# A change to a kernel

A Trainium2 kernel in raw Bass. Each change is traced through the code before it is run; then its result is given, and at the end why.

## The inputs

From the reference program:

~~~python
kernel_name = 'mk_perceiver_d2_seqx_r8_9f3bbb'
~~~

The reference program's inputs, by name, type and shape:

~~~text
x: float32 [8, 32, 256]
ctx_2048: float32 [8, 512, 256]
mask_BxSx4224_bf0: bool [8, 32, 528]
L0_xattn_ln_w: float32 [256]
L0_xattn_ln_b: float32 [256]
L0_xattn_wq: float32 [2048, 256]
L0_xattn_wq_scale: float32 []
L0_xattn_q_in_scale: float32 [256]
L0_xattn_wqx: float32 [2048, 256]
L0_xattn_wqx_scale: float32 []
L0_xattn_qx_in_scale: float32 [256]
L0_xattn_wk: float32 [1024, 256]
L0_xattn_wk_scale: float32 []
L0_xattn_k_in_scale: float32 [256]
L0_xattn_wv: float32 [1024, 256]
L0_xattn_wv_scale: float32 []
L0_xattn_v_in_scale: float32 [256]
L0_xattn_w_kv_x: float32 [2048, 256]
L0_xattn_qln_w: float32 [128]
L0_xattn_qln_b: float32 [128]
L0_xattn_kln_w: float32 [128]
L0_xattn_kln_b: float32 [128]
L0_xattn_qxln_w: float32 [128]
L0_xattn_qxln_b: float32 [128]
L0_xattn_kxln_w: float32 [128]
L0_xattn_kxln_b: float32 [128]
L0_xattn_wproj: float32 [256, 4096]
L0_xattn_proj_w_scale: float32 []
L0_xattn_proj_in_scale: float32 []
L0_xattn_proj_smooth: float32 [4096]
L0_attn_Wq: float32 [256, 256]
L0_attn_Wk: float32 [256, 256]
L0_attn_Wv: float32 [256, 256]
L0_attn_Wo: float32 [256, 256]
L0_ffn_w_router: float32 [2, 256]
L0_ffn_w_fc: float32 [2, 1024, 256]
L0_ffn_w_proj: float32 [2, 256, 1024]
L1_xattn_wq: float32 [256, 256]
L1_xattn_wk: float32 [256, 256]
L1_xattn_wv: float32 [256, 256]
L1_xattn_wo: float32 [256, 256]
L1_attn_x_q: float32 [1, 1, 256]
L1_attn_x_k: float32 [1, 1, 256]
L1_attn_x_v: float32 [1, 1, 256]
L1_attn_Wq: float32 [256, 256]
L1_attn_Wk: float32 [256, 256]
L1_attn_Wv: float32 [256, 256]
L1_attn_emb0: float32 [1, 1, 256]
L1_attn_emb1: float32 [1, 1, 256]
L1_ffn_router_weight: float32 [64, 256]
L1_ffn_gate_up_proj: float32 [64, 256, 192]
L1_ffn_down_proj: float32 [64, 96, 256]
~~~

## The kernel

This version passes the check below. Parts that the changes do not touch are left out, as marked.

~~~python
from contextlib import ExitStack
import concourse.bass as bass
from concourse import mybir
from concourse.alu_op_type import AluOpType as ALU
F32 = mybir.dt.float32
F32R = mybir.dt.float32r
BF16 = mybir.dt.bfloat16
I16 = mybir.dt.int16
I32 = mybir.dt.int32
ACT = mybir.ActivationFunctionType
X = mybir.AxisListType.X
P = 128
NB, S, D = 8, 32, 256
TB = P // S
NT = NB * S // P
CC = D // P
KV = 512
KT = KV // P
HD, NH, NG = 128, 16, 8
# ... lines 20 to 27 left out
SCHMITT = 0.001
ME, MI, MK, CAP = 64, 96, 8, 128
MC = ME * MI // P
SLOTS = 6
VEC = {}
# ... lines 33 to 39 left out
QX, K_, V_, Q_ = range(4)
# ... lines 41 to 43 left out
    def step(ins):
        done[0] += 1
        ins.then_inc(sem, 1)
        eng.wait_ge(sem, done[0])
    return step
def program(nc, A, out, stages):
    ctx = ExitStack()
    with ctx:
# ... lines 52 to 59 left out
        ctx_slots, ctx_slots_r = sb2("ctx_slots", [P, 4096])
# ... lines 61 to 67 left out
        work, work_r = sb2("work", [P, 5120])
# ... lines 69 to 72 left out
        part = sb("part", [P, NT, D])
# ... lines 74 to 79 left out
        ident = sb("ident", [P, P])
# ... lines 81 to 98 left out
        krs = sb("krs", [P, NB * KT * NG])
        ktmp = sb("ktmp", [P, NB * KT * NG])
# ... lines 101 to 112 left out
        ps = ctx.enter_context(nc.psum_tensor("ps", [P, 8, 512], F32))
# ... lines 114 to 135 left out
        cat_core, cat_x = qxT, qT
# ... lines 137 to 141 left out
        prob = work[:, 0:2048].rearrange("p (n o) -> p n o", n=4)
# ... lines 143 to 157 left out
        wpj = ctx_slots[:, 0:4096].rearrange("p (n o) -> p n o", o=D)
# ... lines 159 to 163 left out
        ctxN_all = [w16[:, :].rearrange("p (b k d) -> p b k d", b=TB, k=KT),
                    kvx[:, 0:4096].rearrange("p (b k d) -> p b k d", b=TB, k=KT)]
# ... lines 166 to 169 left out
        pDT = work[:, 2560:3584].rearrange("p (t k q) -> p t k q", t=NT, k=KT)
# ... lines 171 to 173 left out
        we = qx_r[:, 2048:3584].rearrange("p (w c o) -> p w c o", w=3, c=CC)
        emb = qx_r[:, 3584:4096].rearrange("p (w o) -> p w o", w=2)
        xx = work[:, 0:512].rearrange("p (n s) -> p n s", s=S)
        mix = work[:, 512:2048].rearrange("p (w c t) -> p w c t", w=3, c=CC)
        hold = work[:, 2048:3072]
# ... lines 179 to 188 stand in the diff
        w_parts = qo_r[:, :].rearrange("p (m n) -> p m n", m=2)[:, :, 0:(SLOTS - 1) * 768] \
            .rearrange("p m (n o) -> p m n o", o=768)
        w_parts5 = w16_r[:, 0:1536].rearrange("p (m o) -> p m o", m=2)
# ... lines 192 to 211 left out
        def vcol(name, c=0, n=1):
            at = VEC[name][0] + c
            return vec[:, at:at + n]
        ld_x, ld_vec, ld_wkx, ld_wqx, ld_wkv, ld_wq, ld_wp1, ld_wp2 = (
# ... lines 216 to 226 left out
        ct_high, tile_high, tile_low, wp_high, wp_low = (
            sem(n) for n in ("ct_high", "tile_high", "tile_low", "wp_high", "wp_low"))
        k_done, k_summed, k_rs = sem("k_done"), sem("k_summed"), sem("k_rs")
# ... lines 230 to 234 left out
        core_done, cat_y, cat_done = sem("core_done"), sem("cat_y"), sem("cat_done")
        half1_done, half1_copied, half2_done = sem("half1_done"), sem("half1_copied"), sem("half2_done")
        ld_norm_sel, sel_rounded, kt_done, kt_copied = sem("ld_norm_sel"), sem("sel_rounded"), sem("kt_done"), sem("kt_copied")
# ... lines 238 to 240 left out
        qb_high, qb_low, kb_high, kb_low, nb_high, nb_low, xt_high = (
            sem(n) for n in ("qb_high", "qb_low", "kb_high", "kb_low", "nb_high", "nb_low", "xt_high"))
# ... lines 243 to 254 left out
        e_mixed, eq_done, ev_exp, e_bits, ev_ready, es_done, es_shift, es_exp, e_blocks, eo_done = (
            sem("e_" + n) for n in ("mixed", "q_done", "v_exp", "bits", "v_ready", "s_done", "s_shift", "s_exp",
# ... lines 257 to 263 left out
        x_ready = sem("x_ready")
        block = ctx.enter_context(nc.Block())
        UNITS = [(w, T, j) for w, n in ((QX, 4), (K_, 2), (V_, 2), (Q_, 4)) for j in range(n) for T in range(NT)]
        NORMED = [u for u in UNITS if u[0] != V_]
        FILL = [("key", i) for i in range(32)] + [x for i in range(16) for x in (("qp", i), ("key", 32 + i))]
# ... lines 269 to 281 stand in the diff
                     ps[m * 32:(m + 1) * 32, B_BANKS[n], m * P:(m + 1) * P]) for m in range(4)]
        def normed_no(n):
            return NORMED.index(UNITS[n])
# ... lines 285 to 287 left out
        def _(sp):
# ... lines 289 to 291 left out
            sp.dma_start(ident[:, :], A["ident"]).then_inc(ld_vec, 16)
# ... lines 293 to 315 left out
            sp.dma_start(wproj, A["wproj"][:, 0:NH, :]).then_inc(ld_wp1, 16)
# ... lines 317 to 320 left out
            sp.dma_start(w8[0:NB * NG, :], A["norm_sel"]).then_inc(ld_norm_sel, 16)
            load_ctxT(10)
            sp.dma_start(kv_r[:, :], A["wb"]).then_inc(ld_wb, 16)
            sp.wait_ge(half1_done, 1)
            sp.dma_start(wproj, A["wproj"][:, NH:2 * NH, :]).then_inc(ld_wp2, 16)
# ... lines 326 to 334 left out
            sp.wait_ge(vx_done, NG)
# ... lines 336 to 351 left out
            sp.wait_ge(x_ready, stages)
# ... lines 353 to 355 left out
        def _(pool):
# ... lines 357 to 364 left out
            def tile_low_part(t):
                pool.wait_ge(tile_high, t + 1)
                at = ctxT[:, (t // KT) % 2, :, (t % KT) * P:(t % KT + 1) * P]
                nc.gpsimd.tensor_tensor(ctx_lo[:, (t // KT) % 2, :, (t % KT) * P:(t % KT + 1) * P], at,
                                        ctx_hi[:, t % 4, :, :], ALU.subtract).then_inc(tile_low, 1)
# ... lines 370 to 372 left out
                tiles_ahead(f, tile_low_part)
            for f in range(6, FIRST_FILL):
                tiles_ahead(f, tile_low_part)
# ... lines 376 to 382 stand in the diff
            def round_cat(n, dst):
                pool.wait_ge(cat_y, n + 1)
                step(nc.gpsimd.tensor_tensor(s32[:, n % 2, :], ybf[:, n % 2, :], tbf[:, n % 2, :], ALU.add))
                i0, i1 = s32[:, n % 2, :], tbf[:, n % 2, :]
                if dst.shape[1] == 4:
                    i0 = i0.rearrange("p (h t) -> p h t", h=4)
                    i1 = i1.rearrange("p (h t) -> p h t", h=4)
                else:
# ... lines 391 to 397 stand in the diff
                T, gp = n // 4, n % 4
                round_cat(n, cat_core[:, 4 * gp:4 * gp + 4, T * P:(T + 1) * P])
                for f in range(CORE_FILL[n], CORE_FILL[n + 1]):
                    tiles_ahead(f, tile_low_part)
            def values_low(b):
                pool.wait_ge(nb_high, b + 1)
                nc.gpsimd.tensor_tensor(ctxN_low[:, b % 2], ctxN[:, b % 2], ctxN_high[:, b % 2],
                                        ALU.subtract).then_inc(nb_low, 1)
            for b in range(NB):
                for p in range(4):
# ... lines 408 to 410 left out
                    nc.gpsimd.tensor_scalar(prob[:, p, :], prob[:, p, :], xinv[:, p:p + 1], None,
# ... lines 412 to 414 left out
            for g in range(NG):
# ... lines 416 to 418 left out
            def weights_low(n, i):
                pool.wait_ge(w_high, i * SLOTS + (n + 1))
                nc.gpsimd.tensor_tensor(w_part(1, n), slots[n], w_part(0, n), ALU.subtract).then_inc(w_low, 1)
# ... lines 422 to 430 left out
        def _(act):
            act.wait_ge(ld_vec, 16 * 2)
            for n in range(4):
                act.wait_ge(cn_done, n + 1)
                nc.scalar.activation(wc[:, 2 * n:2 * n + 2, :].rearrange("p g c -> p (g c)"), ps[:, n, :],
                                     ACT.Copy).then_inc(cn_copied, 1)
            act.wait_ge(h_turned, 1)
            for c in range(CC):
                nc.scalar.activation(hT[:, c, :], ps[:, 7, c * 256:(c + 1) * 256], ACT.Identity,
                                     bias=vcol("ln_b", c), scale=vcol("ln_w", c)).then_inc(h_copied, 1)
            for n in range(4):
                act.wait_ge(ct_done, n + 1)
                c, half = n // 2, n % 2
                nc.scalar.activation(wcT_hi[:, c, half * 512:(half + 1) * 512], ps[:, 4 + n % 2 if n < 2 else n - 2, :],
                                     ACT.Copy).then_inc(ct_high, 1)
            def tile_high_part(t):
                act.wait_ge(ld_ctxT[(t // KT) % 2], 16 * (t // KT // 2 + 1))
                if t >= 4:
                    act.wait_ge(k_done, 2 * (t - 3))
                nc.scalar.activation(ctx_hi[:, t % 4, :, :], ctxT[:, (t // KT) % 2, :, (t % KT) * P:(t % KT + 1) * P],
                                     ACT.Copy).then_inc(tile_high, 1)
            def weights_high_part(n):
# ... lines 453 to 461 left out
                for c in range(CC):
                    last = nc.scalar.activation(w_hi[w == Q_][:, n % 2, c], wt[:, c, j * 512:(j + 1) * 512], ACT.Copy,
                                                scale=vcol("sc_qx", w * CC + c))
                last.then_inc(wp_high, 1)
            def fill(f):
                tiles_ahead(f, tile_high_part)
                kind, i = FILL[f]
                if kind == "key":
                    act.wait_ge(k_done, i + 1)
                    b, k = i // 8, i % 8
                    for h in range(4):
                        col = kss[:, k // 2, b, (k % 2) * 4 + h:(k % 2) * 4 + h + 1]
                        at = ps[:, f % 2, h * HD:(h + 1) * HD]
                        last = nc.scalar.activation(at, at, ACT.Square, accum_out=col)
                    last.then_inc(k_summed, 1)
                else:
                    g, c = i // 2, i % 2
                    act.wait_ge(qp_done, i + 1)
                    dst = qp[:, c, :, g * 64:(g + 1) * 64].rearrange("p b (h s) -> p h b s", h=HQ)
                    nc.scalar.activation(dst, ps[:, f % 2, :].rearrange("p (h b s) -> p h b s", h=HQ, b=NB),
                                         ACT.Copy).then_inc(qp_copied, 1)
            for t in range(TILE_LEAD):
                tile_high_part(t)
            for f in range(6):
                fill(f)
            for n in range(2):
                weights_high_part(n)
            for f in range(6, FIRST_FILL):
                fill(f)
            act.wait_ge(rsc_ready, 1)
            def turned(m):
                w, T, j = NORMED[m]
                act.wait_ge(qn_turned, m + 1)
                dst, scale, bias = {QX: (qxT, axw[:, 0:1], axw[:, 1:2]),
                                    K_: (kT, vcol("kln_w"), vcol("kln_b")),
                                    Q_: (qT, vcol("qln_w"), vcol("qln_b"))}[w]
                nc.scalar.activation(dst[:, 4 * j:4 * j + 4, T * P:(T + 1) * P],
                                     ps[:, 6 + m % 2, :].rearrange("p (h t) -> p h t", h=4),
                                     ACT.Identity, bias=bias, scale=scale).then_inc(qn_copied, 1)
            m = 0
            for n, (w, T, j) in enumerate(UNITS):
                if n % 2 == 0 and 2 <= n // 2 + 1 < len(UNITS) // 2:
                    weights_high_part(n // 2 + 1)
                if w == V_:
                    act.wait_ge(proj_done, n + 1)
                    nc.scalar.activation(vv[:, T, j * 512:(j + 1) * 512], ps[:, 2 + n % 4, :], ACT.Copy,
                                         scale=vcol("ws", V_)).then_inc(v_copied, 1)
                if n >= 4 and UNITS[n - 4][0] != V_:
                    turned(m)
                    m += 1
# ... lines 512 to 525 stand in the diff
            def queries_high(b):
                if b == 0:
                    act.wait_ge(qp_copied, 16)
                    act.wait_ge(s_done, NT)
                if b >= 2:
                    act.wait_ge(xs_done, 4 * (b - 1))
                nc.scalar.activation(q_high[:, b % 2], qp[:, :, b, :], ACT.Copy).then_inc(qb_high, 1)
            def keys_high(b):
# ... lines 534 to 536 left out
                nc.scalar.activation(ctxT_high[:, b % 2], ctxT[:, b % 2], ACT.Copy).then_inc(kb_high, 1)
            def values_high(b):
                act.wait_ge(ld_ctxN[b % 2], 16 * (b // 2 + 1))
                nc.scalar.activation(ctxN_high[:, b % 2], ctxN[:, b % 2], ACT.Copy).then_inc(nb_high, 1)
            def turned_high(b, p):
                act.wait_ge(xt_done, 4 * b + p + 1)
# ... lines 543 to 549 stand in the diff
            nc.scalar.activation(w8_r[0:NB * NG, :], w8[0:NB * NG, :], ACT.Copy).then_inc(sel_rounded, 1)
            act.wait_ge(kt_done, 1)
            nc.scalar.activation(krT[0], ps[0:NB * NG, 4, :], ACT.Copy).then_inc(kt_copied, 1)
            def r_copy(b, p):
# ... lines 554 to 556 left out
                nc.scalar.activation(rsb[:, p % 2, :], ps[:, 4, :], ACT.Copy).then_inc(xr_copied, 1)
            def x_exp(b, p):
# ... lines 559 to 561 left out
                nc.scalar.activation(prob[:, p, :], ps[:, p, :], ACT.Exp, bias=xnm[:, p:p + 1], scale=SM,
                                     accum_out=xsum[:, p:p + 1]).then_inc(xs_exp, 1)
            def x_out(b):
                act.wait_ge(xo_done, b + 1)
                nc.scalar.activation(qp[:, 0, b, :], ps[:, 6, :], ACT.Copy).then_inc(xo_copied, 1)
# ... lines 567 to 592 left out
            for n in range(2):
                act.wait_ge(bq_done, n + 1)
                nc.scalar.activation(qkB[:, 0, 2 * n:2 * n + 2, :].rearrange("p j t -> p (j t)"), ps[:, n, :],
                                     ACT.Copy).then_inc(bq_copied, 1)
            for T in range(NT):
                act.wait_ge(bs_shift, T + 1)
                nc.scalar.activation(sB[:, T], sB[:, T], ACT.Exp, scale=AH ** -0.5).then_inc(bs_exp, 1)
                act.wait_ge(bv_done, T + 1)
                nc.scalar.activation(vB[:, T, :], ps[:, T, :], ACT.Copy).then_inc(bv_copied, 1)
# ... lines 602 to 611 left out
            for n in range(2 * FU):
# ... lines 613 to 615 left out
                nc.scalar.activation(halfC[:, n % 4, :], ps[:, n % 4, :], ACT.Copy, scale=0.5).then_inc(ch_half, 1)
                if n == 0:
                    act.wait_ge(cl_shift, 1)
                    nc.scalar.activation(c2[:, 1], c2[:, 0], ACT.Exp).then_inc(cl_exp, 1)
# ... lines 620 to 624 left out
            nc.scalar.activation(qD[:, :, :].rearrange("p c t -> p (c t)"), ps[:, 0, :], ACT.Copy).then_inc(dq_copied, 1)
            for T in range(NT):
                act.wait_ge(ds_max, T + 1)
                nc.scalar.activation(pD[:, T, :], ps[:, 3 + T, :], ACT.Exp, bias=xnm[:, T:T + 1], scale=D ** -0.5,
                                     accum_out=xsum[:, T:T + 1])
                nc.scalar.activation(pDn[:, T, :], ps[:, 5 - 4 * T, 0:S], ACT.Exp, bias=xnm[:, T:T + 1],
                                     scale=D ** -0.5, accum_out=xsum[:, 2 + T:3 + T]).then_inc(ds_exp, 1)
            act.wait_ge(dv_done, 1)
            nc.scalar.activation(vD[:, :, :].rearrange("p t o -> p (t o)"), ps[:, 2, :], ACT.Copy).then_inc(dv_copied, 1)
            for T in range(NT):
                act.wait_ge(dt_done, T + 1)
                nc.scalar.activation(pDT[:, T, :, :].rearrange("p k q -> p (k q)"), ps[:, 6 + T, :],
                                     ACT.Copy).then_inc(dt_copied, 1)
# ... lines 638 to 645 stand in the diff
                if not first:
                    act.wait_ge(dn_done, i * SLOTS + (n + 1 - SLOTS))
                nc.scalar.activation(w_part(0, n), slots[n], ACT.Copy).then_inc(w_high, 1)
# ... lines 649 to 655 stand in the diff
            act.wait_ge(fl_shift, 1)
            nc.scalar.activation(work[:, 0:128], work[:, 0:128], ACT.Exp).then_inc(fl_exp, 1)
            def hidden(n, i, first=False, split=True):
                act.wait_ge(gu_done, i * SLOTS + (n + 1))
# ... lines 660 to 667 left out
                nc.scalar.activation(hw_parts[:, 0, n % 3, :], hwF[:, n % 2, :], ACT.Copy).then_inc(hw_high, 1)
# ... lines 669 to 676 left out
        def _(dve):
            step = steps(dve, dve_step)
            def rsqrt(y, v, tmp, done=None):
                step(nc.vector.tensor_scalar(y.bitcast(I32), v.bitcast(I32), -0.5, float(0x5f3759df), ALU.mult, ALU.add))
                for i in range(3):
                    step(nc.vector.tensor_tensor(tmp, y, y, ALU.mult))
                    step(nc.vector.scalar_tensor_tensor(out=tmp, in0=tmp, scalar=-0.5, in1=v, op0=ALU.mult, op1=ALU.mult))
                    last = nc.vector.scalar_tensor_tensor(out=y, in0=tmp, scalar=1.5, in1=y, op0=ALU.add, op1=ALU.mult)
# ... lines 685 to 688 left out
            def layer_norm(n, src, dst):
# ... lines 690 to 695 left out
                nc.vector.tensor_scalar(ve[:, :], mv[:, :, 1], EPS, None, ALU.add).then_inc(ln_ve, 1)
# ... lines 697 to 713 left out
            for n in range(4):
                dve.wait_ge(ct_high, n + 1)
                c, half = n // 2, n % 2
                nc.vector.tensor_tensor(wcT_lo[c][:, half * 512:(half + 1) * 512], ps[:, 4 + n % 2 if n < 2 else n - 2, :],
                                        wcT_hi[:, c, half * 512:(half + 1) * 512], ALU.subtract).then_inc(ct_copied, 1)
# ... lines 719 to 730 left out
            nc.vector.tensor_tensor(work_r[:, 2048:4096], sq, tq, ALU.subtract).then_inc(xq_ready, 1)
# ... lines 732 to 774 left out
            for T in range(NT):
# ... lines 776 to 779 left out
                if T == 0:
                    dve.wait_ge(qn_turned, len(NORMED))
                step(nc.vector.tensor_reduce(m16, sv, X, ALU.max))
                nc.vector.tensor_tensor(pv, sv, m16.unsqueeze(2).broadcast_to([P, NH, S]),
                                        ALU.subtract).then_inc(s_shift, 1)
            for T in range(NT):
# ... lines 786 to 788 left out
                step(nc.vector.tensor_reduce(ssum[:, n16], pv, X, ALU.add))
                step(nc.vector.reciprocal(sinv[:, n16], ssum[:, n16]))
                step(nc.vector.tensor_tensor(pv, pv, sinv[:, n16].unsqueeze(2).broadcast_to([P, NH, S]), ALU.mult))
                for b in range(TB):
                    r = slice(b * S, (b + 1) * S)
                    last = nc.vector.transpose(ptb[r, T * NH:(T + 1) * NH, r], selfp[r, T, :]
                                               .rearrange("p (h t) -> p h t", h=NH))
                last.then_inc(s_blocks, 1)
            def clip_cat(n, src, scale, shape):
                if n >= 2:
                    dve.wait_ge(cat_done, n - 1)
                step(nc.vector.tensor_tensor(s32[:, n % 2, :].rearrange(*shape[:1], **shape[1]), src, scale, ALU.mult))
# ... lines 801 to 805 left out
            for n in range(8):
                T, gp = n // 4, n % 4
                dve.wait_ge(core_done, n + 1)
                clip_cat(n, ps[:, 4 + n % 4, :].rearrange("p (h t) -> p h t", h=4),
                         rsm[:, 4 * gp:4 * gp + 4].unsqueeze(2).broadcast_to([P, 4, P]),
                         ("p (h t) -> p h t", dict(h=4)))
            def queries_low(b):
                dve.wait_ge(qb_high, b + 1)
                nc.vector.tensor_tensor(q_low[:, :, b, :], qp[:, :, b, :], q_high[:, b % 2],
                                        ALU.subtract).then_inc(qb_low, 1)
            def keys_low(b):
# ... lines 817 to 828 stand in the diff
                dve.wait_ge(xs_exp, n + 1)
                nc.vector.reciprocal(xinv[:, n % 4:n % 4 + 1], xsum[:, n % 4:n % 4 + 1]).then_inc(xs_inv, 1)
            def turned_copy(n):
# ... lines 832 to 838 stand in the diff
                nc.vector.tensor_copy(qp[:, 1, b, :], ps[:, 7, :]).then_inc(xo_copied, 1)
            for b in range(NB):
                for p in range(4):
# ... lines 842 to 844 left out
                    step(nc.vector.tensor_tensor_reduce(out=ps[:, p, :], in0=ps[:, p, :], in1=rsb[:, p % 2, :],
                                                        scale=1.0, scalar=-3.0e38, op0=ALU.mult, op1=ALU.max,
# ... lines 847 to 849 left out
                    if b + 1 < NB and p == 0:
                        queries_low(b + 1)
# ... lines 852 to 854 left out
                        turned_copy(n - 4)
                    if b + 1 < NB and p == 0:
                        keys_low(b + 1)
# ... lines 858 to 867 stand in the diff
            x_out(NB - 1)
            for g in range(NG):
                dve.wait_ge(vx_done, g + 1)
                clip_cat(8 + g, ps[:, g % 4, :].rearrange("p (b h s) -> p h b s", b=NB, h=HQ),
                         rsm[:, NH + 2 * g:NH + 2 * g + 2].unsqueeze(2).unsqueeze(3).broadcast_to([P, HQ, NB, S]),
                         ("p (h b s) -> p h b s", dict(h=HQ, b=NB)))
            dve.wait_ge(half2_done, 1)
            for T in range(NT):
                step(nc.vector.tensor_tensor(part[:, T, :], part[:, T, :], ps[:, 6 + T, 0:D], ALU.add))
                last = nc.vector.scalar_tensor_tensor(out=x[:, T, :], in0=part[:, T, :], scalar=osc[:, 0:1],
                                                      in1=x[:, T, :], op0=ALU.mult, op1=ALU.add)
            last.then_inc(x_ready, 1)
            dve.wait_ge(x_ready, 1)
            def softmax_shift(scores, dst, rows, mask, done):
                m, n = dst.shape[1], dst.shape[2]
                step(nc.vector.tensor_tensor(dst, scores, mask.unsqueeze(1).unsqueeze(1).broadcast_to([P, m, n, S]),
                                             ALU.add))
                top = rows.rearrange("p (m n) -> p m n", m=m)
                step(nc.vector.tensor_reduce(top, dst, X, ALU.max))
                nc.vector.tensor_tensor(dst, dst, top.unsqueeze(3).broadcast_to([P, m, n, S]),
                                        ALU.subtract).then_inc(done, 1)
            def softmax_blocks(e, rows, inv, done):
                m, n = e.shape[1], e.shape[2]
                tot = rows.rearrange("p (m n) -> p m n", m=m)
                step(nc.vector.tensor_reduce(tot, e, X, ALU.add))
                step(nc.vector.reciprocal(inv, rows))
                step(nc.vector.tensor_tensor(e, e, inv.rearrange("p (m n) -> p m n", m=m).unsqueeze(3)
                                             .broadcast_to([P, m, n, S]), ALU.mult))
# ... lines 896 to 899 left out
            def add_to_x(src, n):
                for T in range(NT):
                    last = nc.vector.tensor_tensor(x[:, T, :], x[:, T, :], src[:, T * D:(T + 1) * D], ALU.add)
                last.then_inc(x_ready, 1)
                dve.wait_ge(x_ready, n)
# ... lines 905 to 911 left out
            for T in range(NT):
                dve.wait_ge(bs_done, T + 1)
                nc.vector.tensor_tensor(sB[:, T].rearrange("p (j m) t -> p m j t", m=4),
                                        ps[:, 4 * T:4 * T + 4, 0:4 * S].rearrange("p m (j t) -> p m j t", t=S),
                                        causal[:, :].unsqueeze(1).unsqueeze(1).broadcast_to([P, 4, 4, S]),
                                        ALU.add).then_inc(bs_read, 1)
# ... lines 918 to 920 left out
                nc.vector.tensor_tensor(sB[:, T], sB[:, T], top.unsqueeze(2).broadcast_to([P, NH, S]),
                                        ALU.subtract).then_inc(bs_shift, 1)
# ... lines 923 to 941 left out
            last.then_inc(x_ready, 1)
            dve.wait_ge(x_ready, 2)
# ... lines 944 to 949 left out
            nc.vector.tensor_tensor(lg, logits, top.unsqueeze(2).broadcast_to([P, NT, FE]),
                                    ALU.subtract).then_inc(cl_shift, 1)
# ... lines 952 to 966 left out
            for e, we_ in ((0, w0), (1, w1)):
                for T in range(NT):
                    last = nc.vector.scalar_tensor_tensor(out=x[:, T, :], in0=ps[:, 4 + e, T * D:(T + 1) * D],
                                                          scalar=we_[:, T:T + 1], in1=x[:, T, :],
                                                          op0=ALU.mult, op1=ALU.add)
                step(last)
            nc.vector.nop().then_inc(x_ready, 1)
# ... lines 974 to 976 left out
            for T in range(NT):
# ... lines 978 to 981 left out
                nc.vector.tensor_scalar(xnm[:, T:T + 1], xmx[:, T:T + 1], -(D ** -0.5), None, ALU.mult) \
                    .then_inc(ds_max, 1)
            for T in range(NT):
                dve.wait_ge(ds_exp, T + 1)
                for b in range(TB):
                    r = slice(b * S, (b + 1) * S)
                    last = nc.vector.transpose(ptb[r, T, r], pDn[r, T, :])
                last.then_inc(d_blocks, 1)
            step(nc.vector.tensor_tensor(xmx[:, 0:2], xsum[:, 0:2], xsum[:, 2:4], ALU.add))
            step(nc.vector.reciprocal(xinv[:, 0:2], xmx[:, 0:2]))
            dve.wait_ge(do_done, NT)
            for T in range(NT):
                nc.vector.tensor_scalar(oD[:, T, :], ps[:, 0, T * D:(T + 1) * D], xinv[:, T:T + 1], None,
                                        ALU.mult).then_inc(do_norm, 1)
            dve.wait_ge(dx_done, 1)
            add_to_x(ps[:, 2, :], 4)
            layer_norm(5, x, hn).then_inc(ln_out, 1)
            dve.wait_ge(h_copied, 2 + 4)
# ... lines 1000 to 1024 stand in the diff
            dve.wait_ge(es_exp, 1)
# ... lines 1026 to 1036 stand in the diff
                                    ALU.subtract).then_inc(h_low, 1)
            dve.wait_ge(fl_done, 1)
            logits = ps[:, 6, 0:NT * ME].rearrange("p (t e) -> p t e", t=NT)
            step(nc.vector.tensor_reduce(smx[:, 0:2], logits, X, ALU.max))
            nc.vector.tensor_tensor(prF, logits, smx[:, 0:2].unsqueeze(2).broadcast_to([P, NT, ME]),
                                    ALU.subtract).then_inc(fl_shift, 1)
            dve.wait_ge(fl_exp, 1)
            step(nc.vector.tensor_reduce(ssum[:, 0:2], prF, X, ALU.add))
            step(nc.vector.reciprocal(sinv[:, 0:2], ssum[:, 0:2]))
            step(nc.vector.tensor_tensor(prF, prF, sinv[:, 0:2].unsqueeze(2).broadcast_to([P, NT, ME]), ALU.mult))
# ... lines 1047 to 1053 left out
            step(nc.vector.tensor_reduce(ssum[:, 2:4], top8, X, ALU.add))
            step(nc.vector.reciprocal(sinv[:, 2:4], ssum[:, 2:4]))
# ... lines 1056 to 1070 left out
            nc.vector.tensor_tensor(wpB[0:ME, :], r1F[0:ME, :], midF[0:ME, :], ALU.subtract).then_inc(f_parts, 1)
            def hidden_low(n, i, first=False):
# ... lines 1073 to 1075 left out
                nc.vector.tensor_tensor(hw_parts[:, 1, n % 3, :], hwF[:, n % 2, :], hw_parts[:, 0, n % 3, :],
                                        ALU.subtract).then_inc(hw_low, 1)
            def weigh(n, i, first=False):
                at = i * SLOTS + (n + 1)
                dve.wait_ge(silu_done, at)
# ... lines 1081 to 1084 left out
                dve.wait_ge(t1_done, at)
                dve.wait_ge(wt_done, at)
# ... lines 1087 to 1102 left out
            last.then_inc(x_ready, 1)
        @block.tensor
        def _(pe):
# ... lines 1106 to 1130 left out
            def fill(f):
                if f >= 2:
                    kind, i = FILL[f - 2]
                    pe.wait_ge(k_summed if kind == "key" else qp_copied, i + 1)
                kind, i = FILL[f]
                if kind == "key":
                    b, k = i // 8, i % 8
                    pe.wait_ge(tile_low, i // 2 + 1)
                    cols = slice((k % 2) * 512, (k % 2 + 1) * 512)
                    for at, (tp, wp) in enumerate(PARTS):
                        for c in range(CC):
                            tile = ctx_lo[:, b % 2, c, (k // 2) * P:(k // 2 + 1) * P] if tp else ctx_hi[:, i // 2 % 4, c, :]
                            last = mm(ps[:, f % 2, :], tile, wcT_lo[c][:, cols] if wp else wcT_hi[:, c, cols],
                                      start=(at == 0 and c == 0), stop=(at == 2 and c == CC - 1))
                    last.then_inc(k_done, 1)
                else:
                    g, c = i // 2, i % 2
                    pe.wait_ge(qn_copied, 8)
                    mm(ps[:, f % 2, :], wc[:, g, c * P:(c + 1) * P], qxT[:, 2 * g:2 * g + 2, :], start=True,
                       stop=True).then_inc(qp_done, 1)
            pe.wait_ge(ct_copied, 4)
            pe.wait_ge(cn_copied, 4)
            for f in range(FIRST_FILL):
                fill(f)
            pe.wait_ge(xq_ready, 1)
            def turn_heads(m):
# ... lines 1157 to 1159 left out
                for h in range(4):
                    last = nc.tensor.transpose(ps[:, 6 + m % 2, h * P:(h + 1) * P], qn[:, m % 4, h * HD:(h + 1) * HD],
                                               ident[:, :])
                last.then_inc(qn_turned, 1)
            m = 0
            for n, (w, T, j) in enumerate(UNITS):
# ... lines 1166 to 1178 left out
                if n >= 4 and UNITS[n - 4][0] != V_:
                    turn_heads(m)
                    m += 1
# ... lines 1182 to 1190 stand in the diff
            for T in range(NT):
                for h in range(NH):
                    for b in range(TB):
                        tok = slice(T * P + b * S, T * P + (b + 1) * S)
# ... lines 1195 to 1201 stand in the diff
                if gp == 0:
                    pe.wait_ge(s_blocks, T + 1)
                if n >= 4:
                    pe.wait_ge(cat_y, n - 3)
                for i in range(2):
                    g = 2 * gp + i
                    last = mm(ps[:, 4 + n % 4, i * 256:(i + 1) * 256], vv[:, T, g * HD:(g + 1) * HD],
                              ptb[:, T * NH + 2 * g:T * NH + 2 * g + 2, :], start=True, stop=True)
                last.then_inc(core_done, 1)
                for f in range(CORE_FILL[n], CORE_FILL[n + 1]):
                    fill(f)
            def project(h, cat, done=None):
                for T in range(NT):
                    last = mm(ps[:, 6 + T, 0:D], cat[:, h, T * P:(T + 1) * P], wproj[:, h, :],
                              start=(h == 0), stop=(h == NH - 1))
                if h == NH - 1:
                    last.then_inc(done, 1)
# ... lines 1219 to 1222 left out
            def x_scores(b, p):
# ... lines 1224 to 1226 left out
                for c in range(CC):
                    queries = (q_high[:, b % 2, c, p * P:(p + 1) * P], q_low[:, c, b, p * P:(p + 1) * P])
                    keys = (ctxT_high[:, b % 2, c, :], ctx_lo[:, b % 2, c, :])
                    for at, (qpart, kpart) in enumerate(PARTS):
                        last = mm(ps[:, p, :], queries[qpart], keys[kpart], start=(c == 0 and at == 0),
                                  stop=(c == CC - 1 and at == 2))
                last.then_inc(xs_done, 1)
            def x_norms(b, p):
                n = 4 * b + p
                if n:
                    pe.wait_ge(xr_copied, n)
                mm(ps[:, 4, :], norm_sel[:, n, :], krT[0], start=True, stop=False)
                mm(ps[:, 4, :], norm_sel[:, n, :], krT[1], start=False, stop=True).then_inc(xr_done, 1)
# ... lines 1240 to 1249 stand in the diff
                pe.wait_ge(xt_copied, 4 * (b + 1))
                pe.wait_ge(nb_low, b + 1)
                if b:
                    pe.wait_ge(xo_copied, 2 * b)
                for c in range(CC):
                    for k in range(KT):
                        values = [v[:, b % 2, k, c * P:(c + 1) * P] for v in (ctxN_high, ctxN_low)]
                        for at, (vpart, ppart) in enumerate(PARTS):
# ... lines 1258 to 1263 stand in the diff
                if b == 1:
# ... lines 1265 to 1290 stand in the diff
            x_outputs(NB - 1)
            pe.wait_ge(xo_copied, 2 * NB)
            pe.wait_ge(ld_masks, 16 * 5)
            pe.wait_ge(ld_wp2, 16)
            for g in range(NG + 3):
                if g < NG:
# ... lines 1297 to 1302 left out
                if g >= 3:
                    pe.wait_ge(cat_done, 8 + g - 2)
                    if g == 3:
                        pe.wait_ge(xo_copied, 2 * NB)
                    for h in (2 * (g - 3), 2 * (g - 3) + 1):
                        project(h, cat_x, half2_done)
            def turn(src, bank, done):
                for c in range(CC):
                    for T in range(NT):
                        last = nc.tensor.transpose(ps[:, bank, c * 256 + T * P:c * 256 + (T + 1) * P],
                                                   src[:, T, c * P:(c + 1) * P], ident[:, :])
# ... lines 1314 to 1320 left out
            def tokens(bank, src, wt, done):
                for T in range(NT):
                    for c in range(CC):
                        last = mm(ps[:, bank, T * D:(T + 1) * D], src[:, c, T * P:(T + 1) * P], wt[:, c, :],
                                  start=(c == 0), stop=(c == CC - 1))
                last.then_inc(done, 1)
# ... lines 1327 to 1395 left out
            for T in range(NT):
# ... lines 1397 to 1401 left out
                for b in range(TB):
                    tok = slice(T * P + b * S, T * P + (b + 1) * S)
# ... lines 1404 to 1407 left out
            tokens(2, hT, wd[:, 2], dv_done)
            for T in range(NT):
                pe.wait_ge(ds_exp, T + 1)
                for k in range(KT):
                    last = nc.tensor.transpose(ps[:, 6 + T, k * P:(k + 1) * P], pD[:, T, k * P:(k + 1) * P], ident[:, :])
                last.then_inc(dt_done, 1)
            pe.wait_ge(dv_copied, 1)
            for T in range(NT):
# ... lines 1416 to 1419 left out
                mm(ps[:, 0, T * D:(T + 1) * D], ptb[:, T, :], vD[:, T, :], start=True, stop=False, skip_group_check=True)
                for k in range(KT):
                    for b in range(TB):
                        last = mm(ps[b * S:(b + 1) * S, 0, T * D:(T + 1) * D], pDT[:, T, k, b * S:(b + 1) * S],
                                  ctxN_all[T][:, b, k, :], start=False, stop=(k == KT - 1),
                                  tile_position=(0, b * S), skip_group_check=True)
                last.then_inc(do_done, 1)
            pe.wait_ge(do_norm, 2)
            turn(oD, 1, dot_done)
            pe.wait_ge(dot_copied, 1)
# ... lines 1430 to 1441 stand in the diff
                    for b in range(TB):
                        tok = slice(T * P + b * S, T * P + (b + 1) * S)
                        last = mm(ps[b * S:(b + 1) * S, 3 + m, T * 64 + j * S:T * 64 + (j + 1) * S],
                                  bits[m * RB:(m + 1) * RB, 0, j, tok], bits[m * RB:(m + 1) * RB, 1, j, tok],
# ... lines 1446 to 1448 left out
            pe.wait_ge(ev_ready, 1)
            for T in range(NT):
                for h in range(RH):
                    m, j = h % 2, h // 2
                    last = mm(ps[:, 5, T * D + h * RB:T * D + (h + 1) * RB], ptb[:, m * 4 + T * 2 + j, :],
                              vE[:, T, h * RB:(h + 1) * RB], start=True, stop=True)
# ... lines 1455 to 1462 left out
            def gate_up(n, i):
                pe.wait_ge(w_low, i * SLOTS + (n + 1))
                for half in range(2):
                    for at, (wp, hp) in enumerate(PARTS):
# ... lines 1467 to 1483 left out
            def token_weights(n, i):
                at = i * SLOTS + n
# ... lines 1486 to 1496 left out
            def step(n, i, first=False, last_turn=False):
                if not (last_turn and n + 2 >= SLOTS):
                    m, j = (n + 2) % SLOTS, i + (n + 2) // SLOTS
                    pe.wait_ge(hw_done, i * SLOTS + (n + 1))
                    gate_up(m, j)
                    token_weights(m, j)
                down(n, i, first=first and n == 0, last_one=last_turn and n == SLOTS - 1)
# ... lines 1504 to 1581 left out
~~~

## The check

Each version is built for the chip and then run in the instruction-level simulator with its race detector on. The run must end, and the outputs must be finite and agree with the reference within bounds. A version can fail by a data race, a semaphore race, a deadlock, NaN or inf, wrong values, a read of memory that it has not written, or a refusal by the build. The simulator fills memory that was never written with NaN and refuses most reads of bytes that still belong to an earlier tile. The race detector takes semaphore waits and drains, with what follows from them, as order. Queue order serves between TensorE's matmuls and transposes, except in the row-tile case below; on another engine it does not order a compute instruction's write after an earlier compute instruction's read, whatever the distance. It also counts as data races, when nothing orders them, two engines on one PSUM bank and 32-partition quadrant, reads included; two matmuls from different row tiles of one tiling mode into one bank and quadrant; and two Pool instructions in which different Q7 cores both read or both write the same 16 partitions, the cores being counted from each operand's start partition. A wait on an engine's compute instruction covers its earlier compute instructions. Most reads of SBUF or PSUM bytes last written under another tensor's name are refused, padding included.

## Change 1, to the kernel above

~~~diff
--- before.py
+++ after.py
@@ -179,10 +179,11 @@
         seen = work[:, 3072:4096]
         bits = work[:, 4096:4608].bitcast(BF16).rearrange("p (w j t) -> p w j t", w=2, j=2)
         bitf = work[:, 0:1024]
-        vE = work[:, 1024:1536].rearrange("p (t o) -> p t o", t=NT)
-        sE = work[:, 1536:1792].rearrange("p (m n t) -> p m n t", m=2, t=S)
+        vE = work[:, 1536:2048].rearrange("p (t o) -> p t o", t=NT)
+        sE = work[:, 1024:1280].rearrange("p (m n t) -> p m n t", m=2, t=S)
         y1 = work[:, 2048:2560].rearrange("p (t o) -> p t o", t=NT)
-        y0 = work[:, 2560:3072].rearrange("p (t o) -> p t o", t=NT)
+        xe = work[:, 4608:5120].rearrange("p (t o) -> p t o", t=NT)
+        e10 = ktmp[:, 0:D]
         sel = kv_r[:, 0:3072].bitcast(I16)
         sel_bf = kv_r[:, 0:3072].bitcast(BF16)
         slots = [kvx[:, n * 768:(n + 1) * 768] for n in range(SLOTS)]
@@ -269,13 +270,15 @@
         FILL += [("key", i) for i in range(48, 8 * NB)]
         FIRST_FILL = 10
         AFTER = [FIRST_FILL + 2 * (n + 1) for n in range(len(UNITS))]
-        CORE_FILL = [AFTER[-1] + 10 + n for n in (0, 1, 2, 3, 4, 6, 8, 10, 12)]
+        CORE_FILL = [AFTER[-1] + 12 + n for n in (0, 1, 2, 3, 4, 5, 6, 8, 10)]
         TILE_LEAD = 3
         def tiles_ahead(f, split):
             kind, i = FILL[f]
             if kind == "key" and i % 2 == 0 and i // 2 + TILE_LEAD < NB * KT:
                 split(i // 2 + TILE_LEAD)
         B_BANKS = (2, 3, 4, 5, 6, 7, 2, 3)
+        def turn_bank(n):
+            return 5 if n < 4 * (NB - 1) else n % 4
         def diagonal(n):
             T, j = n // 4, n % 4
             return [(atBT[m * 32:(m + 1) * 32, j, T * P:(T + 1) * P],
@@ -376,7 +379,7 @@
             for n in range(len(UNITS)):
                 for f in range(AFTER[n] - 2, AFTER[n]):
                     tiles_ahead(f, tile_low_part)
-            for f in range(AFTER[-1], AFTER[-1] + 2):
+            for f in range(AFTER[-1], AFTER[-1] + 4):
                 tiles_ahead(f, tile_low_part)
             pool.wait_ge(proj_done, len(UNITS))
             nc.gpsimd.memset(w8[:, :], 0.0).then_inc(ptb_zero, 1)
@@ -391,7 +394,7 @@
                     i0 = i0.rearrange("p (h t) -> p h t", h=2)
                     i1 = i1.rearrange("p (h t) -> p h t", h=2)
                 nc.gpsimd.tensor_tensor(dst, i0, i1, ALU.subtract).then_inc(cat_done, 1)
-            for f in range(AFTER[-1] + 2, CORE_FILL[0]):
+            for f in range(AFTER[-1] + 4, CORE_FILL[0]):
                 tiles_ahead(f, tile_low_part)
             pool.wait_ge(qp_done, 16)
             for n in range(8):
@@ -512,14 +515,17 @@
                 for f in range(AFTER[n] - 2, AFTER[n]):
                     fill(f)
             while m < len(NORMED):
+                if m == len(NORMED) - 2:
+                    for f in range(AFTER[-1], AFTER[-1] + 2):
+                        fill(f)
                 turned(m)
                 m += 1
-            for f in range(AFTER[-1], AFTER[-1] + 2):
+            for f in range(AFTER[-1] + 2, AFTER[-1] + 4):
                 fill(f)
             for T in range(NT):
                 act.wait_ge(s_shift, T + 1)
                 nc.scalar.activation(selfp[:, T, :], selfp[:, T, :], ACT.Exp, scale=SM).then_inc(s_exp, 1)
-                for f in range(AFTER[-1] + 2 + 4 * T, AFTER[-1] + 6 + 4 * T):
+                for f in range(AFTER[-1] + 4 + 4 * T, AFTER[-1] + 8 + 4 * T):
                     fill(f)
             for f in range(AFTER[-1] + 10, len(FILL)):
                 fill(f)
@@ -543,7 +549,8 @@
                 if b:
                     act.wait_ge(xo_done, b)
                 nc.scalar.activation(pT_parts[0][:, :, p * P:(p + 1) * P],
-                                     ps[:, 5, :].rearrange("p (k q) -> p k q", k=KT), ACT.Copy).then_inc(xt_high, 1)
+                                     ps[:, turn_bank(4 * b + p), :].rearrange("p (k q) -> p k q", k=KT),
+                                     ACT.Copy).then_inc(xt_high, 1)
             queries_high(0)
             keys_high(0)
             act.wait_ge(ld_norm_sel, 16)
@@ -638,8 +645,8 @@
             act.wait_ge(dot_done, 1)
             nc.scalar.activation(oDT[:, :, :].rearrange("p c t -> p (c t)"), ps[:, 1, :], ACT.Copy).then_inc(dot_copied, 1)
             copy_h(4)
-            act.wait_ge(eq_done, 3)
-            nc.scalar.activation(vE[:, :, :].rearrange("p t o -> p (t o)"), ps[:, 2, :], ACT.Exp, scale=-1.0) \
+            act.wait_ge(eq_done, 1)
+            nc.scalar.activation(vE[:, :, :].rearrange("p t o -> p (t o)"), ps[:, 2, :], ACT.Tanh, scale=0.5) \
                 .then_inc(ev_exp, 1)
             def weights_high(n, i, first=False):
                 act.wait_ge(ld_slot[n], (i + 1) * 16)
@@ -649,7 +656,7 @@
             for n in range(3):
                 weights_high(n, 0, first=True)
             act.wait_ge(es_shift, 1)
-            nc.scalar.activation(work[:, 1536:1792], work[:, 1536:1792], ACT.Exp).then_inc(es_exp, 1)
+            nc.scalar.activation(work[:, 1024:1280], work[:, 1024:1280], ACT.Exp).then_inc(es_exp, 1)
             copy_h(5)
             act.wait_ge(h_copied, 2 + 5)
             nc.scalar.activation(hT_parts[:, 0, :, :], hT[:, :, :], ACT.Copy).then_inc(h_high, 1)
@@ -817,12 +824,15 @@
                 dve.wait_ge(kb_high, b + 1)
                 nc.vector.tensor_tensor(ctx_lo[:, b % 2], ctxT[:, b % 2], ctxT_high[:, b % 2],
                                         ALU.subtract).then_inc(kb_low, 1)
-            queries_low(0)
-            keys_low(0)
             dve.wait_ge(k_summed, 8 * NB)
             kv = kss[:, :, :, :].rearrange("p k b g -> p (k b g)")
             step(nc.vector.tensor_scalar(kv, kv, 1.0 / HD, EPS, ALU.mult, ALU.add))
             rsqrt(krs[:, :], kv, ktmp[:, :], k_rs)
+            queries_low(0)
+            keys_low(0)
+            dve.wait_ge(half1_done, 1)
+            for T in range(NT):
+                nc.vector.tensor_copy(part[:, T, :], ps[:, 6 + T, 0:D]).then_inc(half1_copied, 1)
             dve.wait_ge(kt_copied, 1)
             nc.vector.tensor_tensor(krT[1], ps[0:NB * NG, 4, :], krT[0], ALU.subtract).then_inc(kt_copied, 1)
             def sum_inverse(n):
@@ -832,7 +842,7 @@
                 p = n % 4
                 dve.wait_ge(xt_high, n + 1)
                 nc.vector.tensor_tensor(pT_parts[1][:, :, p * P:(p + 1) * P],
-                                        ps[:, 5, :].rearrange("p (k q) -> p k q", k=KT),
+                                        ps[:, turn_bank(n), :].rearrange("p (k q) -> p k q", k=KT),
                                         pT_parts[0][:, :, p * P:(p + 1) * P], ALU.subtract).then_inc(xt_copied, 1)
             def x_out(b):
                 dve.wait_ge(xo_done, b + 1)
@@ -858,10 +868,6 @@
                     if p:
                         sum_inverse(n - 1)
                 sum_inverse(4 * b + 3)
-                if b == 0:
-                    dve.wait_ge(half1_done, 1)
-                    for T in range(NT):
-                        nc.vector.tensor_copy(part[:, T, :], ps[:, 6 + T, 0:D]).then_inc(half1_copied, 1)
             x_out(NB - 2)
             for p in range(4):
                 turned_copy(4 * (NB - 1) + p)
@@ -1000,25 +1006,28 @@
             hv = hT[:, :, :].rearrange("p c (b s) -> p (c b) s", s=S)
             nc.vector.tensor_scalar(xx[:, :, 0:1], hv[:, :, 0:1], -1.0, None, ALU.mult)
             step(nc.vector.tensor_tensor(xx[:, :, 1:S], hv[:, :, 0:S - 1], hv[:, :, 1:S], ALU.subtract))
-            for w in range(3):
+            for w in (2, 0, 1):
                 for c in range(CC):
                     last = nc.vector.scalar_tensor_tensor(out=mix[:, w, c, :], in0=work[:, c * 256:(c + 1) * 256],
                                                           scalar=vcol("xmix", w * CC + c), in1=hT[:, c, :],
                                                           op0=ALU.mult, op1=ALU.add)
                 last.then_inc(e_mixed, 1)
-            dve.wait_ge(eq_done, 3)
+            nc.vector.tensor_tensor(xe, x[:, :, :], emb[:, 0, :].unsqueeze(1).broadcast_to([P, NT, D]), ALU.add)
+            nc.vector.tensor_tensor(e10, emb[:, 1, :], emb[:, 0, :], ALU.subtract)
+            nc.vector.memset(hold.rearrange("p (n s) -> p n s", s=S)[:, :, 0:1], 0.0)
             for w in range(2):
-                nc.vector.tensor_scalar(hold[:, w * 512:(w + 1) * 512], ps[:, w, :], -SCHMITT, None, ALU.is_ge)
-                last = nc.vector.tensor_scalar(seen[:, w * 512:(w + 1) * 512], ps[:, w, :], SCHMITT, None, ALU.is_gt)
-            step(last)
-            step(nc.vector.memset(hold.rearrange("p (n s) -> p n s", s=S)[:, :, 0:1], 0.0))
-            step(nc.vector.tensor_tensor_scan(bitf, hold, seen, 0.0, ALU.min, ALU.max))
-            nc.vector.tensor_scalar(bits.rearrange("p w j t -> p (w j t)"), bitf, 2.0, -1.0, ALU.mult,
-                                    ALU.add).then_inc(e_bits, 1)
+                dve.wait_ge(eq_done, 2 + w)
+                at = slice(w * 512, (w + 1) * 512)
+                nc.vector.tensor_scalar(hold[:, at].rearrange("p (n s) -> p n s", s=S)[:, :, 1:S],
+                                        ps[:, w, :].rearrange("p (n s) -> p n s", s=S)[:, :, 1:S], -SCHMITT, None,
+                                        ALU.is_ge)
+                step(nc.vector.tensor_scalar(seen[:, at], ps[:, w, :], SCHMITT, None, ALU.is_gt))
+                step(nc.vector.tensor_tensor_scan(bitf[:, at], hold[:, at], seen[:, at], 0.0, ALU.min, ALU.max))
+                nc.vector.tensor_scalar(bits[:, w, :, :].rearrange("p j t -> p (j t)"), bitf[:, at], 2.0, -1.0,
+                                        ALU.mult, ALU.add).then_inc(e_bits, 1)
             dve.wait_ge(ev_exp, 1)
             vf = vE[:, :, :].rearrange("p t o -> p (t o)")
-            step(nc.vector.tensor_scalar(vf, vf, 1.0, None, ALU.add))
-            nc.vector.reciprocal(vf, vf).then_inc(ev_ready, 1)
+            nc.vector.tensor_scalar(vf, vf, 0.5, 0.5, ALU.mult, ALU.add).then_inc(ev_ready, 1)
             dve.wait_ge(es_done, 1)
             softmax_shift(ps[:, 3:5, 0:128].rearrange("p m (n t) -> p m n t", t=S), sE, smx[:, 0:8], causal[:, :],
                           es_shift)
@@ -1026,11 +1035,9 @@
             softmax_blocks(sE, ssum[:, 0:8], sinv[:, 0:8], e_blocks)
             dve.wait_ge(eo_done, 1)
             xo = ps[:, 5, :].rearrange("p (t o) -> p t o", t=NT)
-            step(nc.vector.tensor_scalar(y0, xo, -1.0, 1.0, ALU.mult, ALU.add))
-            nc.vector.tensor_tensor(y0, y0, emb[:, 0, :].unsqueeze(1).broadcast_to([P, NT, D]), ALU.mult)
-            step(nc.vector.tensor_tensor(y1, xo, emb[:, 1, :].unsqueeze(1).broadcast_to([P, NT, D]), ALU.mult))
-            step(nc.vector.tensor_tensor(y1, y1, y0, ALU.add))
-            add_to_x(y1.rearrange("p t o -> p (t o)"), 5)
+            step(nc.vector.tensor_tensor(y1, xo, e10.unsqueeze(1).broadcast_to([P, NT, D]), ALU.mult))
+            nc.vector.tensor_tensor(x[:, :, :], xe, y1, ALU.add).then_inc(x_ready, 1)
+            dve.wait_ge(x_ready, 5)
             layer_norm(6, x, hn).then_inc(ln_out, 1)
             dve.wait_ge(h_high, 1)
             nc.vector.tensor_tensor(hT_parts[:, 1, :, :], hT[:, :, :], hT_parts[:, 0, :, :],
@@ -1182,9 +1189,12 @@
                 for f in range(AFTER[n] - 2, AFTER[n]):
                     fill(f)
             while m < len(NORMED):
+                if m == len(NORMED) - 2:
+                    for f in range(AFTER[-1], AFTER[-1] + 2):
+                        fill(f)
                 turn_heads(m)
                 m += 1
-            for f in range(AFTER[-1], AFTER[-1] + 2):
+            for f in range(AFTER[-1] + 2, AFTER[-1] + 4):
                 fill(f)
             pe.wait_ge(qn_copied, len(NORMED))
             pe.wait_ge(v_copied, 4)
@@ -1195,7 +1205,7 @@
                         last = mm(ps[b * S:(b + 1) * S, 2 + T, h * S:(h + 1) * S], qT[:, h, tok], kT[:, h // HQ, tok],
                                   start=True, stop=True, tile_position=(0, b * S))
                 last.then_inc(s_done, 1)
-            for f in range(AFTER[-1] + 2, AFTER[-1] + 10):
+            for f in range(AFTER[-1] + 4, AFTER[-1] + 12):
                 fill(f)
             for n in range(8):
                 T, gp = n // 4, n % 4
@@ -1240,10 +1250,10 @@
             def x_turn(b, p):
                 n = 4 * b + p
                 pe.wait_ge(xs_norm, n + 1)
-                if n:
+                if 0 < n < 4 * (NB - 1):
                     pe.wait_ge(xt_copied, n)
                 for k in range(KT):
-                    last = nc.tensor.transpose(ps[:, 5, k * P:(k + 1) * P], prob[:, p, k * P:(k + 1) * P],
+                    last = nc.tensor.transpose(ps[:, turn_bank(n), k * P:(k + 1) * P], prob[:, p, k * P:(k + 1) * P],
                                                ident[:, :])
                 last.then_inc(xt_done, 1)
             def x_outputs(b):
@@ -1258,6 +1268,15 @@
                             last = mm(ps[:, 6 + c, :], values[vpart], pT_parts[ppart][:, k, :],
                                       start=(k == 0 and at == 0), stop=(k == KT - 1 and at == 2))
                 last.then_inc(xo_done, 1)
+            pe.wait_ge(ld_wp1, 16)
+            pe.wait_ge(cat_done, 8)
+            for h in range(NH):
+                project(h, cat_core, half1_done)
+            pe.wait_ge(k_rs, 1)
+            for k in range(KT):
+                last = nc.tensor.transpose(ps[0:NB * NG, 4, k * P:(k + 1) * P],
+                                           krs[:, k * NB * NG:(k + 1) * NB * NG], ident[:, :])
+            last.then_inc(kt_done, 1)
             for b in range(NB):
                 pe.wait_ge(qb_low, b + 1)
                 pe.wait_ge(kb_low, b + 1)
@@ -1265,26 +1284,14 @@
                     pe.wait_ge(half1_copied, 2)
                 for p in range(4):
                     x_scores(b, p)
+                    if b == 0 and p == 0:
+                        pe.wait_ge(kt_copied, 2)
+                        pe.wait_ge(sel_rounded, 1)
+                    x_norms(b, p)
+                    if b > 1 and p == 0:
+                        x_outputs(b - 2)
                     if b:
-                        x_norms(b, p)
-                        if b > 1 and p == 0:
-                            x_outputs(b - 2)
                         x_turn(b - 1, p)
-                if b:
-                    continue
-                pe.wait_ge(ld_wp1, 16)
-                pe.wait_ge(cat_done, 8)
-                for h in range(NH):
-                    project(h, cat_core, half1_done)
-                pe.wait_ge(k_rs, 1)
-                for k in range(KT):
-                    last = nc.tensor.transpose(ps[0:NB * NG, 4, k * P:(k + 1) * P],
-                                               krs[:, k * NB * NG:(k + 1) * NB * NG], ident[:, :])
-                last.then_inc(kt_done, 1)
-                pe.wait_ge(kt_copied, 2)
-                pe.wait_ge(sel_rounded, 1)
-                for p in range(4):
-                    x_norms(0, p)
             x_outputs(NB - 2)
             for p in range(4):
                 x_turn(NB - 1, p)
@@ -1430,12 +1437,12 @@
             tokens(2, oDT, wd[:, 3], dx_done)
             turn_h(4, hn, 7)
             pe.wait_ge(e_mixed, 1)
+            tokens(2, mix[:, 2], we[:, 2], eq_done)
+            pe.wait_ge(e_mixed, 2)
             features(0, we[:, 0], mix[:, 0], (0, 1), eq_done)
-            pe.wait_ge(e_mixed, 2)
+            pe.wait_ge(e_mixed, 3)
             features(1, we[:, 1], mix[:, 1], (0, 1), eq_done)
-            pe.wait_ge(e_mixed, 3)
-            tokens(2, mix[:, 2], we[:, 2], eq_done)
-            pe.wait_ge(e_bits, 1)
+            pe.wait_ge(e_bits, 2)
             for T in range(NT):
                 for h in range(RH):
                     m, j = h % 2, h // 2
~~~

### Trace

1. The hunks, in order.
- Layout: `vE` moves to work 1536:2048 and `sE` to 1024:1280. `y0` goes, `xe` takes work 4608:5120, and `e10` takes `ktmp[:, 0:D]`.
- Schedule: `CORE_FILL` now starts at `AFTER[-1] + 12`. `turn_bank(n)` is new: bank 5, or n % 4 for the last batch.
- Pool: the two `tiles_ahead` ranges split at `AFTER[-1] + 4`, not + 2.
- Act fills: two fills move inside the `turned` loop, the next range is + 2 to + 4, and the T loop covers + 4 + 4T to + 8 + 4T.
- Act `turned_high`: uses `turn_bank`.
- Act E stage: Exp becomes Tanh after `eq_done` 1, and the Exp slice of work moves with `sE`.
- DVE: `queries_low(0)` and `keys_low(0)` come after `rsqrt`, and the `part` copies come before the krT subtract.
- DVE E stage: mix order 2, 0, 1, per-half scans, two `e_bits` increments, `xe` and `e10`.
- PE: the same fill moves, `x_turn` banks, half-1 projection and krs transposes ahead of the batch loop, E order changed, `e_bits` wait of 2.

2. The fill counts by hand. `FILL` has 32 keys, then 16 pairs (32 entries), then keys 48 to 63 (16 entries), so len is 80. `UNITS` has (4+2+2+4)·2 = 24 entries, so `AFTER[-1]` = 10 + 48 = 58. The new `CORE_FILL` is 70, 71, 72, 73, 74, 75, 76, 78, 80, which ends at len(FILL).

3. The PE sequence after the units. Fills 58 and 59 come before `turn_heads(18)` (`NORMED` has 20 entries, so len - 2 = 18). Then `range(AFTER[-1] + 2, AFTER[-1] + 4)` gives 60 and 61, and `range(AFTER[-1] + 4, AFTER[-1] + 12)` gives 62 to 69. The core loop runs 70 to 79. Each f appears once.

4. Pool's sequence: up to `AFTER[-1] + 4` gives 58 to 61, up to `CORE_FILL[0]` gives 62 to 69, then the core loop gives 70 to 79. Each appears once, as on PE.

5. Does Act match? Before `turned(18)` it does 58 and 59; then 60 and 61. The T loop at T = 0 does 62 to 65, and at T = 1 does 66 to 69. The next line is printed as unchanged context: `for f in range(AFTER[-1] + 10, len(FILL)):` then `fill(f)`. That is 68 to 79. In the old text the T loop ended at 58 + 2 + 8 = 68, so + 10 joined exactly. In the new text it ends at 70, so Act runs fills 68 and 69 twice, in the order 68, 69, 68, 69, 70. The hunk prints these lines whole, so no unseen line alters the range.

6. What the repeated fill(68) does. `FILL[68]` is ("key", 52). `tiles_ahead` sees i even and 26 + 3 = 29 < 32, so `tile_high_part(29)` runs again. It waits `k_done` ≥ 2·26 = 52, which is already met, and rewrites `ctx_hi[:, 1]` with a second `tile_high` increment. Pool's `tile_low_part(29)` waits only `tile_high` ≥ 30, which the first copy supplies. So Pool may read `ctx_hi[:, 1]` while Act writes it again, and no wait on Act's second copy names `tile_low`.

7. The PSUM side of the repeat. `act.wait_ge(k_done, i + 1)` asks for 53, met long ago. Four Squares then read and write `ps[:, 0, ...]` in place a second time, and overwrite `kss` columns for key 52 with sums of fourth powers. Meanwhile PE's fill(70) is due for the same bank: f % 2 = 0. Its guard is `pe.wait_ge(k_summed ..., i + 1)` with `FILL[68]`, that is 53, supplied by the first fill(68). It also waits `tile_low` ≥ 28, already allowed by earlier tiles. Does any other wait hold fill(70) until after Act's second pass?

8. fill(70) follows the core matmuls of n = 0, which wait `s_blocks` ≥ 1. That hangs on `s_exp` ≥ 1, raised by Act before fills 62 to 65. Nothing printed between asks for a later Act increment than `k_summed` 53. Some of DVE's lines before it are left out, but the bank-0 guard inside fill is the only printed tie, and the second pass adds increments that PE never awaits before fill(70). Thus PE's write of bank 0 and Act's second read and write of bank 0 are unordered in both directions: Act's `k_done` ≥ 53 does not wait for fill(70)'s increment, 55. The same holds for bank 1 with fill(69) and fill(71). The Trainium skill's PSUM page says that two engines on one bank and quadrant at once are a collision.

9. Does the repeat hang anything first? Act's waits in the second pass are all met. `k_summed` ends at 66 rather than 64, and no printed wait needs equality, so nothing stalls. DVE's `k_summed` ≥ 64 is met after only 62 distinct keys, so `kss` may still be written while DVE scales it: a further race, and wrong norms too.

10. Remaining places: `x_turn` banks. The last batch writes banks 0 to 3 after `xs_norm` ≥ n + 1 and without `xt_copied`. `xs_norm` n + 1 follows the Exp that emptied that bank into `prob` p, so the new bank is free. The first `x_turn` needs no copy wait. This closes on `pe.wait_ge(xs_norm, n + 1)`.

11. The E stage. `vE` at 1536:2048 lies on mix w = 2, read by `tokens(2, mix[:, 2], ...)`, and Act waits its `eq_done` 1 before writing. bitf 0:512 lies on `xx`, whose last readers are the w = 1 mixes on DVE; the `step` on `seen` covers them before the scan. bitf 512:1024 lies on mix w = 0, and the second scan comes after `eq_done` 3. `sE` at 1024:1280 lies on mix w = 1, done by `eq_done` 3. Since 0.5·tanh(x/2) + 0.5 is the sigmoid, the values agree.

12. The moved projection. PE waits `ld_wp1` and `cat_done` 8, then krs by `k_rs`. DVE reaches `half1_copied` after `queries_low(0)` and `keys_low(0)`, which depend on Act's `queries_high(0)` and `keys_high(0)`. Act waits there on `qp_copied` 16 and `s_done`, neither of which needs the projection. No cycle appears in the printed lines.

13. Weighing. The fault of steps 5 to 8 is certain on every schedule, since no semaphore separates Act's repeated fills 68 and 69 from PE's fills 70 and 71. It comes well before the E stage. Wrong key norms would follow, but the race detector should speak first. The forecast is a data race on PSUM banks 0 and 1 or on `ctx_hi`.

Verdict before the run: it fails with a data race (chance of passing: 3 in 100).

### Result

The version failed with a data race.

~~~text
RaceCondition: Single-core race (core 0)
READ(ctx_slots) without proper synchronization with prior op WRITE(ctx_slots_r) which is Pool instruction #39, but this READ is only synchronized with Pool instructions through #36.
Prior Instruction I-276 :  PL TensorTensor wait:S[tile_high]>=30 out=[dt.float32r@ctx_slots_r_set+1152:[[4096, 128], [512, 2], [1, 128]]] in=[dt.float32@ctx_slots_set+1152:[[4096, 128], [512, 2], [1, 128]], dt.float32r@work_r_set+4352:[[5120, 128], [1, 256]]] op=AluOpType.subtract  update:S[tile_low]++1
Current Instruction I-999 : ACT Activation wait:S[k_done]>=52 out=[dt.float32r@work_r_set+4352:[[5120, 128], [1, 256]]] in=[dt.float32@ctx_slots_set+1152:[[4096, 128], [512, 2], [1, 128]], 0, 1, 0] func=ActivationFunctionType.Copy  update:S[tile_high]++1
~~~

## Trying a fix

Steps 5 and 6 found it. I-276 is Pool's `tile_low_part(29)` (`tile_high` >= 30), and I-999 is Act's repeated `tile_high_part(29)` (`k_done` >= 52). The message shows the clash at `ctx_slots` +1152, where Pool's output replaces the tile. Act's final fill range must start at + 12.

~~~diff
--- before.py
+++ after.py
@@ -528,5 +528,5 @@
                 for f in range(AFTER[-1] + 4 + 4 * T, AFTER[-1] + 8 + 4 * T):
                     fill(f)
-            for f in range(AFTER[-1] + 10, len(FILL)):
+            for f in range(AFTER[-1] + 12, len(FILL)):
                 fill(f)
             def queries_high(b):
~~~

Act now runs 62 to 69 in the T loop and 70 to 79 after it, so every fill occurs once, as on PE and Pool, and `k_summed` ends at 64. No wait or buffer is added. The remaining risk is a hidden second fault: `xe` and `e10` now read `emb` on DVE before any `eq_done` wait, and the wait for that load likely sits in a left-out line. The other moved parts look ordered, so a pass is more likely than not. Chance of passing: 69 in 100.

The patched version passed the check.

The run confirms that starting Act's last range at 70 removes the repeats of 68 and 69, and that the check then finds no second fault. The patch cures the fault, adds no wait and gives up nothing of the change. The likely left-out wait for the `emb` load stayed a guess. No run tested the other hunks alone, and the patched version was not run on a chip.

## Why change 1 failed

The rule comes from the message: a read needs synchronization with the prior write. Before the change, Act's T loop ended exactly where the last range began, so each tile was copied once, before Pool overwrote it. `tile_high` orders that first copy only. The repeat's earlier waits, up to key 53, imply no more than `tile_low` ≥ 27, which is tile 26.

A chip would be harmed too (not run): Act may copy the low part as the high part, and by the code the repeated Squares rewrite `kss`.

The trace in hindsight. Step 5 decided it. Step 6 names the two reported instructions, but sees their conflict on `ctx_hi` alone, not on `ctx_slots`; steps 7 and 8 follow from the repeat but are not what the message reports.

Step 13 forecasts "a data race on PSUM banks 0 and 1 or on `ctx_hi`": the kind was right, the place was not. That `ctxT` and `ctx_lo` share bytes rests on left-out definitions and shows only in the message.

The counts hold: 80 fills, `k_summed` 66, and 64 reached after 62 distinct keys. The PSUM race and the wrong norms of steps 7 to 9 were not seen in a run; the patched version has neither cause, since its last range starts at 70. Step 10 rested on the left-out `xs_norm` increment. The pass of the patched version bears out steps 10 to 12 for the simulator, though no run tested those hunks alone.

To carry over. When a change shifts hand-written fill ranges on several engines, list every engine's sequence of indices through the last, unchanged range, and check that each index occurs once.
